# A change to a kernel

A Trainium2 kernel in raw Bass. Each change is traced through the code before it is run; then its result is given, and at the end why.

## The inputs

The reference program's inputs, by name, type and shape:

~~~text
x: float32 [32, 56, 128]
ctx_1024: float32 [32, 1500, 128]
L0_attn_Wq: float32 [128, 128]
L0_attn_Wkv: float32 [64, 128]
L0_attn_Wproj: float32 [128, 128]
L0_xattn_Wqkv: float32 [384, 128]
L0_xattn_Wout: float32 [128, 128]
L0_xattn_b_out: float32 [128]
L0_xattn_Wgate: float32 [128, 128]
L0_xattn_b_gate: float32 [128]
L0_xattn_gamma: float32 [128]
L0_xattn_beta: float32 [128]
L0_ffn_w_router: float32 [128, 8]
L0_ffn_b_router: float32 [8]
L0_ffn_w1: float32 [8, 128, 512]
L0_ffn_b1: float32 [8, 512]
L0_ffn_w2: float32 [8, 512, 128]
L0_ffn_b2: float32 [8, 128]
~~~

## The kernel

This version passes the check below. Parts that the changes do not touch are left out, as marked.

~~~python
from contextlib import ExitStack
import numpy as np
import concourse.bass as bass
from concourse import mybir
F32 = mybir.dt.float32
F32R = mybir.dt.float32r
U32 = mybir.dt.uint32
BF16 = mybir.dt.bfloat16
I32 = mybir.dt.int32
ALU = mybir.AluOpType
ACT = mybir.ActivationFunctionType
AX = mybir.AxisListType
B, T, D = 32, 56, 128
S = 1500
NH, HD = 16, 8
NKV = 4
N = B * T
TP = 2 * T
NT = N // TP
CH = 125
NC = S // CH
KB = 500
NB = S // KB
HQ = NH * T
NP = B // 2
HALF = HQ // 2
GH = 4
NG = NH // GH
GC = GH * T
VH = 2
NMX = HQ // 128
E, F, TOPK = 8, 512, 2
CAP = max(1, int(1.25 * N / E))
SLOTS = E * CAP
NQ = SLOTS // TP
FAR = 2 * SLOTS
FT = F // 128
EPS_LN = 1e-5
EPS_NORM = 1e-6
VW = HD + 1
VROW = NH * VW + 14
# ... lines 42 to 48 stand in the diff
CQ = NC // QC
BQ = NC // 4
W_COLS = [("qk", D + NKV * HD), ("v", NKV * HD), ("proj", D), ("xq", D), ("xqp", D), ("xk", D),
          ("xv", D), ("out", D), ("gate", D), ("gamma", 1), ("beta", 1), ("b_out", D), ("b_gate", D),
          ("router", E), ("b_router", E)]
C_COLS = [("ident", 128), ("causal", T), ("mask8", NH // 2), ("mask16", NH), ("mask4", GH), ("cosq", T), ("sinq", T),
          ("cosa", HD), ("sina", HD), ("before", TP), ("ones", TP), ("iota", E), ("slot", E),
          ("dest", TOPK * NT)]
def columns(cols):
    at, out = 0, {}
    for name, n in cols:
        out[name] = (at, at + n)
        at += n
    return out, at
W_AT, W_N = columns(W_COLS)
C_AT, C_N = columns(C_COLS)
def strided(ap, dims, off=0):
    return bass.AP(ap.tensor, ap.offset + off, [list(ap.ap[0])] + [list(d) for d in dims])
def positive(eng, sem, value):
    if not isinstance(value, int) or value > 0:
        eng.wait_ge(sem, value)
class Own:
    def __init__(self, eng, sem):
        self.eng, self.sem, self.n = eng, sem, 0
    def mark(self, ins):
        ins.then_inc(self.sem, 1)
        self.n += 1
    def settle(self):
        self.eng.wait_ge(self.sem, self.n)
    def link(self, ins):
        self.mark(ins)
        self.settle()
class Core:
    def __init__(self, nc, ctx):
        self.nc, self.ctx = nc, ctx
    def sb(self, name, shape, dt=F32):
        return self.ctx.enter_context(self.nc.sbuf_tensor(name, shape, dt))
    def sem(self, name):
        return self.ctx.enter_context(self.nc.semaphore(name))
def layernorm_dve(own, rows, src, dst, stats, mv, rstd, std_wanted, std_done, signal=None):
    for t in range(NT):
        own.mark(own.eng.bn_stats(stats[0:rows, t, :], src[0:rows, t, :]))
    own.settle()
    for t in range(NT):
        own.mark(own.eng.bn_aggr(mv[0:rows, t, :], stats[0:rows, t, :]))
    own.settle()
    own.eng.tensor_scalar(rstd[0:rows, 0, :], mv[0:rows, :, 1], EPS_LN, None, ALU.add).then_inc(std_wanted, 1)
    own.eng.wait_ge(std_done[0], std_done[1])
    own.link(own.eng.reciprocal(rstd[0:rows, 1, :], rstd[0:rows, 0, :]))
    for t in range(NT):
        ins = own.eng.tensor_scalar(dst[0:rows, t, :], src[0:rows, t, :], mv[0:rows, t, 0:1],
                                    rstd[0:rows, 1, t:t + 1], ALU.subtract, ALU.mult)
        if signal is None:
            own.mark(ins)
        else:
            ins.then_inc(signal, 1)
    if signal is None:
# ... lines 106 to 113 stand in the diff
    dve.wait_ge(at["stats_made"], NC * (n + 1))
    dve.tensor_tensor(d, stats[:, :, 1], stats[:, :, 4], ALU.subtract).then_inc(at["var_made"], 1)
    positive(dve, at["rstd_made"], RSTD_STEPS * n)
    dve.tensor_tensor(v, stats[:, :, 2], stats[:, :, 5], ALU.add).then_inc(at["var_made"], 1)
    dve.wait_ge(at["var_made"], done + 2)
    dve.scalar_tensor_tensor(out=d, in0=d, scalar=float(D // 4), in1=d, op0=ALU.mult, op1=ALU.mult)\
       .then_inc(at["var_made"], 1)
# ... lines 121 to 139 stand in the diff
        else:
            positive(pool, at["xn_made"], NC * n)
        pool.tensor_tensor(out, in0, in1, op).then_inc(at["rstd_made"], 1)
def normalise_chunk(act, at, n, half, c):
    if c == 0:
        act.wait_ge(at["rstd_made"], RSTD_STEPS * (n + 1))
    x = at["xin"][0:CH, half, c, :]
    act.activation(x, x, ACT.Identity, bias=at["shift"][:, c:c + 1], scale=at["rstd"][:, c:c + 1])\
       .then_inc(at["xn_made"], 1)
def self_attention(nc, psum, wt, ct, x1, xq_split, start, tables, ins):
    x_rows, x_cols, wpack, cpack, ctx_in, rope, hats, nodes = ins
    hat_dram, node_dram = tables
    W = lambda n: wt[:, W_AT[n][0]:W_AT[n][1]]
    C = lambda n: ct[:, C_AT[n][0]:C_AT[n][1]]
    ident = C("ident")
    NQK = D + NKV * HD
    NHK = NH + NKV
    GT = NT // NGRP
    GN = GT * TP
    LANE = NKV * VW
    with ExitStack() as ctx:
        k = Core(nc, ctx)
        xT = k.sb("a_xT", [128, N])
        xr = k.sb("a_xr", [TP, NT, D])
        qk = k.sb("a_qk", [TP, NGRP, GT, NQK])
        sq = k.sb("a_sq", [TP, NGRP, GT, NQK])
        t1 = k.sb("a_t1", [TP, 2, GT, NQK])
        t2 = k.sb("a_t2", [TP, 2, GT, NQK])
        nrm = k.sb("a_nrm", [TP, 3, NGRP, GT * NHK])
        vx = k.sb("a_vx", [128, NP, NKV, 32])
        qT = k.sb("a_qT", [128, 2, GN])
        kT = k.sb("a_kT", [128, 2, GN + 64 - T])
        qbd = k.sb("a_qbd", [128, 2, 2, NH // 2, T])
        prob = k.sb("a_prob", [128, 3, HQ])
        cr = k.sb("a_cr", [128, 128 + T], BF16)
        oAll = k.sb("a_o", [128, 2, GH, GN])
        rden = k.sb("a_rden", [TP, 2, 2 * GH * NKV])
        y = k.sb("a_y", [TP, 2, GT, D])
        yT = k.sb("a_yT", [128, GN])
# ... lines 179 to 185 left out
        stats = k.sb("a_stats", [TP, GT, 6])
# ... lines 187 to 208 left out
        res_made, var_made, dev_made, second_made, x1_made, xn_made = (
# ... lines 210 to 215 left out
        whole_made = k.sem("a_whole_made")
# ... lines 217 to 250 left out
        def _(pe):
# ... lines 252 to 300 left out
            def attend(m):
# ... lines 302 to 307 left out
                for r in range(2):
                    for j in range(NKV):
                        mm = pe.matmul(psum[32 * j:32 * j + 32, 4 + r, 0:GC], vx[64 * r:64 * r + T, m, j, :],
# ... lines 311 to 334 left out
            def turn_xn(g):
                pe.wait_ge(xn_made, GT * (g + 1))
# ... lines 337 to 397 left out
        def _(act):
            for g in range(NGRP):
                act.dma_start(xT[:, group(g)], x_cols[:, group(g)]).then_inc(got_x[g], 16)
            def evacuate(g):
# ... lines 402 to 408 left out
                for at in (0, 64):
                    act.copy(vx[at:at + T, GT * g:GT * g + GT, :, 0:HD],
# ... lines 411 to 417 left out
            def exponential(n):
# ... lines 419 to 421 left out
                act.activation(prob[:, n % 3, :].rearrange("p (a c) -> p a c", a=2),
                               psum[:, 2 * (n % 2):2 * (n % 2) + 2, 0:HALF], ACT.Exp,
                               scale=HD ** -0.5).then_inc(e_made, 1)
# ... lines 425 to 436 left out
            def second_norm(g):
# ... lines 438 to 441 left out
                for i in range(GT):
                    act.activation(xn[:, i, :], x1[:, GT * g + i, :], ACT.Identity, scale=second[:, g % 2, i:i + 1])\
                       .then_inc(xn_made, 1)
            def xnT_copy(g):
                act.wait_ge(xnT_made, g + 1)
                if g:
                    act.wait_ge(q_made, 2 * g)
                if g == 0:
                    act.wait_ge(got_w, 16)
                act.activation(xnT[:], psum[:, 7, 0:GN], ACT.Identity, bias=W("beta"), scale=W("gamma")).then_inc(xnT_out, 1)
            def high_part(g):
                act.wait_ge(q_summed, g + 1)
                act.copy(q_hi[:, group(g)], q_sum[:, g % 2, :]).then_inc(q_rounded, 1)
            def lengths(first, beyond):
                act.wait_ge(nrm_in, beyond)
                act.activation(nrm[:, 1, first:beyond, :], nrm[:, 0, first:beyond, :], ACT.Sqrt).then_inc(nrm_out, 1)
            evacuate(0)
            lengths(0, 1)
            evacuate(1)
            act.wait_ge(got_c, 16)
            act.copy(cr[:], ct[:, C_AT["ident"][0]:C_AT["causal"][1]]).then_inc(rounded, 1)
            evacuate(2)
            queries_out(0)
            evacuate(3)
            lengths(1, NGRP)
            for n in range(25):
                if n < NP:
                    exponential(n)
                if 1 <= n <= NP:
                    attended(n - 1)
                g, j = divmod(n, GT)
                if j == 2 and g + 1 < NGRP:
                    queries_out(g + 1)
                if n == 3:
                    act.wait_ge(table_got, 32)
                    act.copy(hatr[:], hat32[:]).then_inc(table_made, 1)
                if n == 7:
                    act.copy(noder[:].rearrange("p (c h t) -> p c h t", c=BQ, h=NH),
                             strided(node32[:], [[T, BQ], [0, NH], [1, T]])).then_inc(table_made, 1)
                if j == 2 and 1 <= g <= NGRP:
                    yT_copy(g - 1)
                if j == 0 and 2 <= g <= NGRP + 1:
                    second_norm(g - 2)
                if j == 2 and 2 <= g <= NGRP + 1:
# ... lines 486 to 493 stand in the diff
            high_part(NGRP - 1)
        @block.vector
        def _(dve):
            own = Own(dve, own_v)
            own.link(dve.memset(vx[:], 0.0))
            dve.memset(vx[:, :, :, HD:HD + 1], 1.0).then_inc(vx_ready, 1)
            dve.memset(kT[:, :, GN:], 0.0).then_inc(padded, 1)
            dve.wait_ge(got_c, 16)
            def turned_part(g):
                dve.wait_ge(qk_out, g + 1)
                if g >= 2:
                    dve.wait_ge(d_made, 2 * (g - 1))
                own.mark(dve.tensor_tensor(heads(t1, g % 2), heads(qk, g),
                                           strided(C("cosa")[0:TP], [[0, GT * NHK], [1, HD]]), ALU.mult))
            def squares(g):
                dve.wait_ge(sq_out, g + 1)
                dve.tensor_reduce(nrm[:, 0, g, :], heads(sq, g), AX.X, ALU.add).then_inc(nrm_in, 1)
            def both_parts(g):
                dve.wait_ge(sin_made, 2 * (g + 1))
                own.settle()
                own.mark(dve.tensor_tensor(flat(t1, g % 2), flat(t1, g % 2), flat(t2, g % 2), ALU.add))
            def inverse(first, beyond):
                dve.wait_ge(nrm_out, 1 if first == 0 else 2)
                own.link(dve.tensor_scalar(nrm[:, 2, first:beyond, :], nrm[:, 1, first:beyond, :], EPS_NORM, None,
                                           ALU.add))
                own.link(dve.reciprocal(nrm[:, 0, first:beyond, :], nrm[:, 2, first:beyond, :]))
            def unit(g):
                own.settle()
                dve.tensor_tensor(heads(t1, g % 2), heads(t1, g % 2), strided(nrm[:, 0, g, :], [[1, GT * NHK], [0, HD]]),
                                  ALU.mult).then_inc(qn_made, 1)
            def keys_out(g):
                dve.wait_ge(d_made, 2 * g + 2)
                if g >= 2:
                    dve.wait_ge(s_made, GT * (g - 1))
                dve.tensor_copy(kT[:, g % 2, 0:GN], psum[:, 7, 0:GN]).then_inc(kT_out, 1)
            def normalise(g):
                for a in range(2):
                    dve.wait_ge(turned, 2 * g + a + 1)
# ... lines 532 to 536 left out
                    dve.tensor_tensor(strided(y[:, g % 2, 2 * a:2 * a + 2, :], [[32, 2 * GH], [HD, NKV], [1, HD]]),
                                      strided(p, [[LANE, 2 * GH], [VW, NKV], [1, HD]]),
                                      strided(rden[:, a, :], [[NKV, 2 * GH], [1, NKV], [0, HD]]), ALU.mult)\
                       .then_inc(y_made, 1)
            def first_norm(g):
# ... lines 542 to 545 left out
                dve.tensor_tensor(res[:], psum[0:TP, 6, 0:GT * D].rearrange("p (t d) -> p t d", t=GT), xr[:, tiles, :],
                                  ALU.add).then_inc(res_made, 1)
# ... lines 548 to 551 left out
                for i in range(GT):
                    own.mark(dve.bn_stats(stats[:, i, :], res[:, i, :]))
                own.settle()
                for i in range(GT):
                    dve.bn_aggr(mv[:, i, :], stats[:, i, :]).then_inc(var_made, 1)
                dve.wait_ge(dev_made, g + 1)
                for i in range(GT):
                    dve.tensor_scalar(x1[:, GT * g + i, :], res[:, i, :], mv[:, i, 0:1], dev[:, g % 2, i:i + 1],
                                      ALU.subtract, ALU.mult).then_inc(x1_made, 1)
            def rotate_queries(g):
                for m, (tab, bank) in enumerate((("cosq", 7), ("sinq", 6))):
# ... lines 563 to 565 left out
                    dve.tensor_tensor(q_ab[:, m, :].rearrange("p (b q) -> p b q", q=T),
                                      psum[:, bank, 0:GN].rearrange("p (b q) -> p b q", q=T),
                                      strided(C(tab), [[0, 2 * GT], [1, T]]), ALU.mult).then_inc(q_rot, 1)
# ... lines 569 to 571 left out
                dve.tensor_tensor(q_sum[:, g % 2, :], q_ab[:, 0, :], q_ab[:, 1, :], ALU.add).then_inc(q_summed, 1)
# ... lines 573 to 581 left out
            inverse(0, 1)
            unit(0)
            for g in range(1, NGRP):
                squares(g)
                if g == 1:
                    turned_part(1)
                    both_parts(1)
                    keys_out(0)
            inverse(1, NGRP)
            unit(1)
            turned_part(2)
            both_parts(2)
            unit(2)
            keys_out(1)
            turned_part(3)
            both_parts(3)
            unit(3)
            normalise(0)
            keys_out(2)
            first_norm(0)
            normalise(1)
            keys_out(3)
            first_norm(1)
            rotate_queries(0)
            low_part(0)
            dve.wait_ge(start["ctx_got"][0], CTX_GOT)
            for c in range(NC):
                dve.bn_stats(start["stats"][:, c, :], start["xin"][0:CH, 0, c, :]).then_inc(start["stats_made"], 1)
            variance(dve, start, 0)
            normalise(2)
            first_norm(2)
            rotate_queries(1)
            low_part(1)
            normalise(3)
            first_norm(3)
            rotate_queries(2)
            low_part(2)
            rotate_queries(3)
            low_part(3)
# ... lines 621 to 627 stand in the diff
            pool.wait_ge(got_c, 16)
            own = Own(pool, own_p)
            def deviations(g):
                var, r, s2 = mv[:, :, 1], dev[:, g % 2, :], second[:, g % 2, :]
                a, b = work[:, 0, :], work[:, 1, :]
                if g == 0:
                    pool.wait_ge(known_made, 2)
                if g >= 2:
                    pool.wait_ge(xn_made, GT * (g - 1))
                pool.wait_ge(var_made, GT * (g + 1))
                own.link(pool.tensor_tensor(a, var, known[:, 0, :], ALU.add))
                pool.tensor_tensor(r, a, known[:, 1, :], ALU.pow).then_inc(dev_made, 1)
                pool.wait_ge(dev_made, g + 1)
                own.link(pool.tensor_tensor(a, var, r, ALU.mult))
                own.link(pool.tensor_tensor(b, a, r, ALU.mult))
                own.link(pool.tensor_tensor(a, b, known[:, 0, :], ALU.add))
                pool.tensor_tensor(s2, a, known[:, 1, :], ALU.pow).then_inc(second_made, 1)
            def swapped(g):
                pool.wait_ge(qk_out, g + 1)
                for a in range(2):
                    lo, hi = 4 * a, 4 - 4 * a
                    pool.tensor_tensor(heads(t2, g % 2)[:, :, lo:lo + 4], heads(qk, g)[:, :, hi:hi + 4],
                                       strided(C("sina")[0:TP], [[0, GT * NHK], [1, 4]], lo), ALU.mult)\
                        .then_inc(sin_made, 1)
            swapped(0)
            swapped(1)
            for n in range(NP):
                g, i = divmod(n, GT)
                if i == 0:
                    pool.wait_ge(qT_out, g + 1)
                if n >= 2:
                    pool.wait_ge(s_made, n - 1)
                at = 2 * i * T
                pool.tensor_tensor(qbd[:, n % 2, :, :, :],
                                   strided(qT[:, g % 2, at:at + TP], [[T, 2], [0, NH // 2], [1, T]]),
                                   strided(C("mask8"), [[0, 2], [1, NH // 2], [0, T]]), ALU.mult).then_inc(spread, 1)
                if n in (1, 3):
                    if n == 3:
                        pool.wait_ge(qn_made, 2)
                    else:
                        pool.wait_ge(qn_made, 1)
                    swapped(2 + n // 2)
                if n in (9, 13):
# ... lines 671 to 677 stand in the diff
    C = lambda n: ct[:, C_AT[n][0]:C_AT[n][1]]
    ident = C("ident")
    NVG = NH // VH
    OC = VH * T
    with ExitStack() as ctx:
        k = Core(nc, ctx)
        xin, tab, vx, qh, ctx_got, tab_got = (start[n] for n in ("xin", "tab", "vx", "qh", "ctx_got", "tab_got"))
        stats = start["stats"]
        stats_made, rstd_made, xn_made = (start[n] for n in ("stats_made", "rstd_made", "xn_made"))
        W = lambda n: wt[:, W_AT[n][0]:W_AT[n][1]]
        xT = k.sb("b_xT", [128, 2, S])
        kt = k.sb("b_kt", [128, NB, 2, KB])
        khi = k.sb("b_khi", [128, 2, S], F32R)
        klo = k.sb("b_klo", [128, 2, S], F32R)
        stack = k.sb("b_stack", [128, 2, NG, S], F32R)
        qs = k.sb("b_qs", [96, 2, NG, T])
        qstack = k.sb("b_qstack", [97 + 2 * HAT, 2, QC, NG, GC], F32R)
        qmax = k.sb("b_qmax", [128, 2, NH, T], F32R)
        prob = k.sb("b_prob", [CH, 4, HQ])
        mx = k.sb("b_mx", [128, NMX, NB])
        mx1 = k.sb("b_mx1", [128, NMX])
        mneg = k.sb("b_mneg", [NMX, 128], F32R)
        o_sb = k.sb("b_o", [128, 2 * VH, 2, T])
        q_got = [k.sem("b_q_even"), k.sem("b_q_odd")]
        stack_got = [k.sem("b_stack_even"), k.sem("b_stack_odd")]
        m_got = [k.sem("b_m_even"), k.sem("b_m_odd")]
        o_put = k.sem("b_o_put")
        bias_got = [[k.sem(f"b_bias_{b}_{j}") for j in range(QC)] for b in ("even", "odd")]
        hat_put = k.sem("b_hat_put")
        xT_made, xT_out, k_made, k_rot, k_crossed, k_turned, k_sum, k_hi, k_split = (
            k.sem("b_xT_made"), k.sem("b_xT_out"), k.sem("b_k_made"), k.sem("b_k_rot"), k.sem("b_k_crossed"),
            k.sem("b_k_turned"), k.sem("b_k_sum"), k.sem("b_k_hi"), k.sem("b_k_split"))
        v_made, v_out = k.sem("b_v_made"), k.sem("b_v_out")
        qm_made, qk_made = k.sem("b_qm_made"), k.sem("b_qk_made")
        g_made, g_red, g_max, gT_made, m_made = (k.sem("b_g_made"), k.sem("b_g_red"), k.sem("b_g_max"),
                                                 k.sem("b_gT_made"), k.sem("b_m_made"))
        s_made, e_made, pv_made, o_out = k.sem("b_s_made"), k.sem("b_e_made"), k.sem("b_pv_made"), k.sem("b_o_out")
        block = ctx.enter_context(nc.Block())
# ... lines 716 to 731 left out
        def later(i, n):
            return live(i, n) and (not isinstance(i, int) or n > 0)
        def seq(i, n):
            return 2 * i + n
        def pair(i, n):
            return i + n // 2
        def units(p, c):
            n, at = (p + 2, c - UNIT_AT) if c >= UNIT_AT else (p + 1, c + NC - UNIT_AT)
            return n, range(sum(UNITS[:at]), sum(UNITS[:at + 1]))
        @block.sync
        def _(sp):
# ... lines 743 to 753 left out
            def next_context(i, n, r):
                positive(sp, xT_made, NB * (seq(i, n) - 2) + r + 1)
                piece = slice(PIECE * r, PIECE * (r + 1))
                sp.dma_start(xin[:, n % 2, piece, :], ctx_in[seq(i, n), :, piece]).then_inc(ctx_got[n % 2], 16)
            def next_queries(i, n):
                positive(sp, qk_made, QC * (seq(i, n) - 1))
# ... lines 760 to 762 left out
            def stack_keys(i, n, g):
                if g == 0:
                    sp.wait_ge(k_split, NB * (seq(i, n) + 1))
                    positive(sp, s_made, NC * (seq(i, n) - 1))
# ... lines 767 to 777 left out
            def period(i, p):
                for c in range(NC):
                    if live(i, p) and (c + QC < NC or live(i, p + 2)):
                        sp.wait_ge(s_made, NC * seq(i, p) + c + 1)
                        bias(p, (c + QC) % NC)
# ... lines 783 to 796 left out
        def _(pe):
            def values(i, n, c):
                positive(pe, e_made, NC * seq(i, n) + c + 1)
                if c == 0:
                    pe.wait_ge(v_out, NB * (seq(i, n) + 1))
                    positive(pe, o_out, seq(i, n))
                for half in range(NVG // 4):
                    for j in range(4):
                        g = 2 * j + half
                        mm = pe.matmul(psum[32 * j:32 * j + 32, BV, half * OC:(half + 1) * OC],
                                       vx[:, n % 2, c, VH * VW * g:VH * VW * g + 32],
                                       prob[:, c % 4, OC * g:OC * (g + 1)],
                                       start=(c == 0 and half == 0), stop=(c == NC - 1), skip_group_check=True)
                mm.then_inc(pv_made, 1)
            def scores(i, n, c):
# ... lines 812 to 818 left out
                positive(pe, e_made, NC * seq(i, n) + c - 1)
                for g in range(NG):
                    mm = pe.matmul(psum[0:CH, 2 * (c % 2) + g // 2, GC * (g % 2):GC * (g % 2 + 1)],
                                   stack[0:97 + 2 * HAT, n % 2, g, c * CH:(c + 1) * CH],
                                   qstack[:, n % 2, c % QC, g, :], start=True, stop=True)
                mm.then_inc(s_made, 1)
            def turn(i, n, r):
                pe.wait_ge(xn_made, NC * seq(i, n) + PIECE * (r + 1))
                if r == 0:
                    positive(pe, k_crossed, NB * seq(i, n))
                else:
                    pe.wait_ge(xT_out, NB * seq(i, n) + r)
                for c in range(PIECE):
                    mm = pe.transpose(psum[:, BX, c * CH:(c + 1) * CH], xin[0:CH, n % 2, PIECE * r + c, :],
                                      ident[0:CH, 0:CH])
                mm.then_inc(xT_made, 1)
            def keys(i, n, r):
                if r == 0:
                    pe.wait_ge(xT_out, NB * (seq(i, n) + 1))
                if r == 1:
                    positive(pe, v_out, NB * seq(i, n))
                if r == 2:
                    positive(pe, m_made, seq(i, n))
# ... lines 842 to 845 left out
            def vals(i, n, r):
# ... lines 847 to 850 left out
                for c in range(PIECE):
                    at = (PIECE * r + c) * CH
                    mm = pe.matmul(psum[0:CH, BX, c * D:(c + 1) * D], xT[:, n % 2, at:at + CH], W("xv"),
                                   start=True, stop=True)
                mm.then_inc(v_made, 1)
            def maxima(i, n, j):
# ... lines 857 to 861 left out
                positive(pe, g_red, NU * seq(i, n) + j - 1)
# ... lines 863 to 865 left out
            def period(i, p):
                for c in range(NC):
# ... lines 868 to 877 left out
                        turn(i, p + 3, c - 9)
                    if c == 6 and live(i, p + 1):
                        pe.wait_ge(g_max, seq(i, p + 1) + 1)
                        if live(i, p + 2):
                            pe.wait_ge(k_crossed, NB * seq(i, p + 2) + 2)
                        else:
                            pe.wait_ge(v_out, NB * (seq(i, p + 1) + 1))
                        pe.transpose(psum[0:NMX, BX, 0:128], mx1[:], ident).then_inc(gT_made, 1)
                    for j in js[1:]:
                        if live(i, n):
                            maxima(i, n, j)
                    for d in (2, 1):
                        if c == 0 and live(i, p - 1):
                            values(i, p - 1, NC - d)
                        if c and c % 2 == 0 and live(i, p):
                            values(i, p, c - d)
            periods(pe, period)
            values(0, B - 1, NC - 2)
            values(0, B - 1, NC - 1)
        @block.scalar
        def _(act):
            def out(i, n):
                act.wait_ge(pv_made, NC * (seq(i, n) + 1))
                if n % 2 == 0:
                    positive(act, o_put, 16 * pair(i, n))
                act.copy(o_sb[:, :, n % 2, :], psum[:, BV, 0:2 * OC].rearrange("p (c t) -> p c t", t=T))\
                   .then_inc(o_out, 1)
            def round_keys(i, n, r):
                act.wait_ge(k_sum, NB * seq(i, n) + r + 1)
                if r == 0:
                    positive(act, stack_got[n % 2], 16 * 3 * NG * pair(i, n))
                    positive(act, g_made, NU * (seq(i, n) - 1))
                act.copy(khi[:, n % 2, r * KB:(r + 1) * KB], kt[:, r, 0, :]).then_inc(k_hi, 1)
            NORM_AT = (2, 4, 4, 5, 5, 6, 6, 7, 8, 8, 9, 10)
            def period(i, p):
                for c in range(NC):
                    if live(i, p):
                        act.wait_ge(s_made, NC * seq(i, p) + c + 1)
# ... lines 916 to 923 stand in the diff
                        r, n = c - 1, p + 1
                        act.wait_ge(v_made, NB * seq(i, n) + r + 1)
                        if r == 0:
                            positive(act, pv_made, NC * (seq(i, n) - 1))
                        act.copy(vx[:, n % 2, PIECE * r:PIECE * (r + 1), 0:NH * VW]
                                 .rearrange("p c (h d) -> p c h d", h=NH)[:, :, :, 0:HD],
                                 psum[0:CH, BX, 0:512].rearrange("p (c h d) -> p c h d", c=PIECE, h=NH))\
                           .then_inc(v_out, 1)
                    if c >= 9 and live(i, p + 3):
                        r, n = c - 9, p + 3
                        act.wait_ge(xT_made, NB * seq(i, n) + r + 1)
                        if r == 0:
                            positive(act, v_made, NB * (seq(i, n) - 1))
                            positive(act, k_made, NB * (seq(i, n) - 1))
                        act.activation(xT[:, n % 2, r * KB:(r + 1) * KB], psum[:, BX, 0:KB], ACT.Identity,
                                       bias=W("beta"), scale=W("gamma")).then_inc(xT_out, 1)
                    for t in range(NC):
                        if NORM_AT[t] == c and later(i, p + 3):
                            normalise_chunk(act, start, seq(i, p + 3), (p + 3) % 2, t)
                    if c in (3, 7, 11) and live(i, p + 2):
                        round_keys(i, p + 2, c // 4)
            periods(act, period)
            out(0, B - 1)
        @block.vector
        def _(dve):
            partner = [f // HD * HD + (f % HD + HD // 2) % HD for f in range(32)]
            def reduce(i, n, j):
                r, m = divmod(j, NMX)
                dve.wait_ge(g_made, NU * seq(i, n) + j + 1)
                if j == 0:
                    positive(dve, g_max, seq(i, n))
                dve.tensor_reduce(mx[:, m, r:r + 1], psum[:, BK + (seq(0, n) * NU + j) % 2, 0:KB], AX.X, ALU.max)\
                   .then_inc(g_red, 1)
            def rotate(i, n, r):
                t, rope = kt[:, r, :, :], tab[:, :, r * KB:(r + 1) * KB]
                dve.wait_ge(k_made, NB * seq(i, n) + r + 1)
                positive(dve, k_split, NB * (seq(i, n) - 1) + r + 1)
                dve.tensor_tensor(t[:, 0, :], psum[:, BX, 0:KB], rope[:, 0, :], ALU.mult).then_inc(k_rot, 1)
                dve.stream_shuffle(mask=partner, out=t[:, 1, :], in_=psum[:, BX, 0:KB]).then_inc(k_crossed, 1)
            def statistics(i, n, first):
                if first == 0:
                    dve.wait_ge(ctx_got[n % 2], CTX_GOT * (pair(i, n) + 1))
                    positive(dve, rstd_made, RSTD_STEPS * seq(i, n))
                for c in (first, first + 1):
                    dve.bn_stats(stats[:, c, :], xin[0:CH, n % 2, c, :]).then_inc(stats_made, 1)
            def negate(i, n):
                dve.wait_ge(gT_made, seq(i, n) + 1)
                positive(dve, m_got[(n - 1) % 2], 16 * QC * (pair(i, n - 1) + 1))
                dve.tensor_scalar(mneg[:], psum[0:NMX, BX, 0:128], -1.0, None, ALU.mult)\
                   .then_inc(m_made, 1)
            STATS_AT = (3, 5, 6, 7, 9, 10)
            def period(i, p):
                for c in range(NC):
# ... lines 977 to 987 left out
                    if c in STATS_AT and later(i, p + 4):
                        statistics(i, p + 4, 2 * STATS_AT.index(c))
                    if c == 11 and later(i, p + 4):
# ... lines 991 to 994 left out
        def _(pool):
            mask4 = C("mask4")
            def spread_max(i, n):
                positive(pool, g_made, NU * (seq(i, n) - 1))
                at = seq(i, n) * T
                pool.tensor_tensor(qmax[:, n % 2, :, :], strided(qh[:, bass.ds(at, T)].bitcast(F32), [[0, NH], [1, T]]),
                                   strided(C("mask16"), [[1, NH], [0, T]]), ALU.mult).then_inc(qm_made, 1)
            def spread(i, n, j):
                if j == 0:
                    positive(pool, s_made, NC * (seq(i, n) - 1))
                    pool.wait_ge(q_got[n % 2], 48 * (pair(i, n) + 1))
                pool.tensor_tensor(qstack[0:96, n % 2, j, :, :].rearrange("p g (h q) -> p g h q", h=GH),
                                   strided(qs[:, n % 2, :, :], [[T, NG], [0, GH], [1, T]]),
                                   strided(mask4[0:96], [[0, NG], [1, GH], [0, T]]), ALU.mult).then_inc(qk_made, 1)
            def add_turned(i, n, r):
                t = kt[:, r, :, :]
                pool.wait_ge(k_crossed, NB * seq(i, n) + r + 1)
                pool.tensor_tensor(t[:, 1, :], t[:, 1, :], tab[:, 1, r * KB:(r + 1) * KB], ALU.mult)\
                    .then_inc(k_turned, 1)
                pool.wait_ge(k_turned, NB * seq(i, n) + r + 1)
                pool.tensor_tensor(t[:, 0, :], t[:, 0, :], t[:, 1, :], ALU.add).then_inc(k_sum, 1)
# ... lines 1016 to 1020 left out
            def period(i, p):
                if live(i, p + 1):
                    low_keys(i, p + 1, 2)
                if later(i, p + 3):
# ... lines 1025 to 1041 left out
def mix_and_experts(nc, psum, wt, ct, x1, o_dram, queue, made, ins, out):
# ... lines 1043 to 1050 left out
    with ExitStack() as ctx:
# ... lines 1052 to 1060 left out
        stats = k.sb("c_stats", [TP, NT, 6])
        rstd = k.sb("c_rstd", [TP, 2, NT])
# ... lines 1063 to 1170 left out
        def _(pe):
# ... lines 1172 to 1226 left out
            for e in range(E + 1):
# ... lines 1228 to 1231 left out
                whole = e - 1 if e < E else E
                if e == E:
                    pe.wait_ge(z_out, E)
                elif whole > 0:
                    pe.wait_ge(z_out, whole)
                while whole > 0 and turned < NQ and (turned // 4 + 1) * 4 * TP <= whole * CAP:
# ... lines 1238 to 1246 left out
        def _(act):
# ... lines 1248 to 1257 left out
            act.activation(rstd[:, 0, :], rstd[:, 0, :], ACT.Sqrt).then_inc(std_out, 1)
            evacuate(x2T_made, x2T_out, x2T)
            act.wait_ge(e_in, 1)
            act.activation(rt[:, 1, :, :], rt[:, 0, :, :], ACT.Exp).then_inc(e_out, 1)
# ... lines 1262 to 1275 left out
            def finish(n):
                act.wait_ge(shifted, n + 1)
                for t in range(4 * n, 4 * n + 4):
                    act.activation(gated[:, t, :], y[:, t, :], ACT.Identity, bias=col[:, 0, t:t + 1],
                                   scale=rstd[:, 1, t:t + 1]).then_inc(fin, 1)
            for n in range(4):
                act.wait_ge(std_in, 2 + n)
                act.activation(rstd[:, 0, 4 * n:4 * n + 4], rstd[:, 0, 4 * n:4 * n + 4], ACT.Sqrt).then_inc(std_out, 1)
# ... lines 1284 to 1287 left out
        def _(dve):
# ... lines 1289 to 1292 left out
            for t in range(NT):
# ... lines 1294 to 1297 left out
                dve.tensor_tensor(strided(att[:, t, :], [[4 * HD, 4], [HD, 4], [1, HD]]),
                                  strided(p, [[32, 4], [128, 4], [1, HD]]),
                                  strided(rden[:, t % 2, :], [[4, 4], [1, 4], [0, HD]]), ALU.mult)\
# ... lines 1301 to 1304 left out
            for n in range(4):
                dve.wait_ge(w_made, n + 1)
                dve.tensor_tensor(four(gated, n), bank4(n), strided(W("b_out")[0:TP], [[0, 4], [1, D]]),
                                  ALU.add).then_inc(a_out, 4)
            for n in range(4):
                dve.wait_ge(g_made, n + 1)
                dve.tensor_tensor(four(x2, n), bank4(n), rows("b_gate"), ALU.add).then_inc(g_out, 1)
            dve.wait_ge(sig_out, 1)
            dve.wait_ge(less_made, 1)
            own.link(dve.tensor_tensor(gated[:], gated[:], x2[:], ALU.mult))
            own.link(dve.scalar_tensor_tensor(out=gated[:], in0=x1[:], scalar=2.0, in1=gated[:],
                                              op0=ALU.mult, op1=ALU.add))
            layernorm_dve(own, TP, gated, x2, stats, mv, rstd, std_in, (std_out, 1), x2_made)
            dve.wait_ge(l_made, 1)
            own.link(dve.tensor_tensor(rt[:, 3, :, :], psum[0:TP, 0, 0:NT * E].rearrange("p (t e) -> p t e", e=E),
                                       strided(W("b_router")[0:TP], [[0, NT], [1, E]]), ALU.add))
# ... lines 1321 to 1324 left out
            own.link(dve.tensor_reduce(col[:, 0, :], rt[:, 1, :, :], AX.X, ALU.add))
            own.link(dve.reciprocal(col[:, 1, :], col[:, 0, :]))
            own.link(dve.tensor_tensor(rt[:, 1, :, :], rt[:, 1, :, :], spread(1), ALU.mult))
# ... lines 1328 to 1339 left out
            dve.tensor_tensor(rt[:, 2, :, :], rt[:, 6, :, :], rt[:, 7, :, :], ALU.add).then_inc(sel_made, 1)
# ... lines 1341 to 1343 left out
            for t in range(1, NT):
                own.link(dve.tensor_tensor(rt[:, 3, t, :], rt[:, 3, t - 1, :], rt[:, 4, t - 1, :], ALU.add))
            own.link(dve.tensor_tensor(rt[:, 4, :, :], psum[0:TP, 1, 0:NT * E].rearrange("p (t e) -> p t e", e=E),
                                       rt[:, 3, :, :], ALU.add))
            own.link(dve.tensor_scalar(rt[:, 0, :, :], rt[:, 4, :, :], float(CAP), float(FAR), ALU.is_ge, ALU.mult))
            own.link(dve.tensor_tensor(rt[:, 0, :, :], rt[:, 0, :, :], rt[:, 4, :, :], ALU.add))
            own.link(dve.tensor_tensor(rt[:, 0, :, :], rt[:, 0, :, :], strided(C("slot")[0:TP], [[0, NT], [1, E]]),
                                       ALU.add))
            for n in range(TOPK):
                own.mark(dve.tensor_tensor(rt[:, 2 + n, :, :], rt[:, 0, :, :], rt[:, 6 + n, :, :], ALU.mult))
            own.settle()
            own.link(dve.tensor_reduce(rowf[:], rt[:, 2:4, :, :], AX.X, ALU.add))
            dve.tensor_copy(row[:], rowf[:]).then_inc(rows_made, 1)
            own.link(dve.scalar_tensor_tensor(out=rt[:, 4, :, :], in0=rt[:, 4, :, :], scalar=float(CAP),
                                              in1=rt[:, 1, :, :], op0=ALU.is_lt, op1=ALU.mult))
            for n in range(TOPK):
                own.mark(dve.tensor_tensor(rt[:, 2 + n, :, :], rt[:, 4, :, :], rt[:, 6 + n, :, :], ALU.mult))
            own.settle()
            own.link(dve.tensor_reduce(wk[:], rt[:, 2:4, :, :], AX.X, ALU.add))
            own.link(dve.tensor_tensor(col[:, 0, :], wk[:, 0, :], wk[:, 1, :], ALU.add))
            own.link(dve.tensor_scalar(col[:, 1, :], col[:, 0, :], 1e-6, None, ALU.max))
            own.link(dve.reciprocal(col[:, 0, :], col[:, 1, :]))
            own.link(dve.tensor_tensor(wk[:], wk[:], strided(col[:, 0, :], [[0, TOPK], [1, NT]]), ALU.mult))
            def expert_out(e):
                dve.wait_ge(z_made, e + 1)
                dve.tensor_scalar(obT[:, e * CAP:(e + 1) * CAP], psum[:, 4 + e % 2, 0:CAP], b2s[:, e:e + 1], None,
                                  ALU.add).then_inc(z_out, 1)
# ... lines 1371 to 1384 left out
            for n in range(done, NQ // 4):
                rows_out(n)
            def finish(n):
                q = slice(4 * n, 4 * n + 4)
                dve.wait_ge(std_out, 2 + n)
                own.link(dve.reciprocal(rstd[:, 1, q], rstd[:, 0, q]))
                dve.scalar_tensor_tensor(out=col[:, 0, q], in0=mv[:, q, 0], scalar=-1.0, in1=rstd[:, 1, q],
                                         op0=ALU.mult, op1=ALU.mult).then_inc(shifted, 1)
            for n in range(4):
                tiles = range(4 * n, 4 * n + 4)
                dve.wait_ge(got[n], 16 * TOPK)
                for c in range(TOPK):
                    for t in tiles:
                        own.mark(dve.scalar_tensor_tensor(out=y[:, t, :], in0=picked[:, c, t, :],
                                                          scalar=wk[:, c, t:t + 1],
                                                          in1=x2[:, t, :] if c == 0 else y[:, t, :],
                                                          op0=ALU.mult, op1=ALU.add))
                    own.settle()
                for t in tiles:
                    own.mark(dve.bn_stats(stats[:, t, :], y[:, t, :]))
                own.settle()
                for t in tiles:
                    own.mark(dve.bn_aggr(mv[:, t, :], stats[:, t, :]))
                own.settle()
                dve.tensor_scalar(rstd[:, 0, 4 * n:4 * n + 4], mv[:, 4 * n:4 * n + 4, 1], EPS_LN, None, ALU.add)\
                   .then_inc(std_in, 1)
                if n >= 1:
                    finish(n - 1)
            finish(3)
def decoder_layer(nc, x_rows, x_cols, ctx_in, wpack, cpack, rope, hats, nodes, w1, b1, w2, b2, out):
    xq_split = nc.dram_tensor("xq_split", [2, B, 32, NG, T], F32, kind="Internal").ap()
    node_dram = nc.dram_tensor("bias_nodes", [128, BQ * HQ], F32, kind="Internal").ap()
    o_dram = nc.dram_tensor("o_sums", [NT, 128, 2 * VH, 2, T], F32, kind="Internal").ap()
    queue = nc.dram_tensor("queue", [SLOTS, D + 1], F32, kind="Internal").ap()
    made = nc.dram_tensor("made", [TOPK * N, D], F32, kind="Internal").ap()
    with ExitStack() as ctx:
        k = Core(nc, ctx)
        psum = ctx.enter_context(nc.psum_tensor("psum", [128, 8, 512], F32))
        wt = k.sb("wt", [128, W_N])
# ... lines 1424 to 1430 stand in the diff
            start[name] = k.sb("ctx_" + name, [CH, NC] + {"stats": [6]}.get(name, []))
        for name in CONTEXT_SIGNALS:
            start[name] = k.sem("ctx_" + name)
        hat_dram = nc.dram_tensor("bias_hats", [1 + 2 * HAT, S], F32, kind="Internal").ap()
        self_attention(nc, psum, wt, ct, x1, xq_split, start, (hat_dram, node_dram),
                       (x_rows, x_cols, wpack, cpack, ctx_in, rope, hats, nodes))
        cross_attention(nc, psum, wt, ct, xq_split, (hat_dram, node_dram), o_dram, start, ctx_in)
        mix_and_experts(nc, psum, wt, ct, x1, o_dram, queue, made, (w1, b1, w2, b2), out)
def resize_weights(n_in, n_out):
    step = n_in / n_out
    at = (np.arange(n_out) + 0.5) * step - 0.5
    w = np.maximum(0.0, 1.0 - np.abs(at[None, :] - np.arange(n_in)[:, None]) / max(step, 1.0))
    return w / w.sum(0, keepdims=True)
def rotary(positions, width):
    half = width // 2
    inv = (np.float32(1.0) / np.float32(10000.0) ** (np.arange(0, width, 2, dtype=np.float32) / np.float32(width)))
    ang = (np.arange(positions, dtype=np.float32)[:, None] * inv[None, :].astype(np.float32)).astype(np.float32)
    cos, sin = np.cos(ang.astype(np.float64)), np.sin(ang.astype(np.float64))
    return np.concatenate([cos, cos], 1), np.concatenate([-sin, sin], 1), half
def half_precision_pair(a):
    a = a.astype(np.float32)
    bits = a.view(np.uint32).astype(np.uint64)
    hi = ((bits + 0x800) & 0xFFFFF000).astype(np.uint32).view(np.float32)
    return hi, (a - hi).astype(np.float32)
def constants():
    c = np.zeros((128, C_N), np.float32)
    def put(name, a):
        lo, _ = C_AT[name]
        c[:a.shape[0], lo:lo + a.shape[1]] = a
    p = np.arange(128)
    put("ident", np.eye(128))
    put("mask16", (p[:, None] // HD == np.arange(NH)[None, :]) * 1.0)
    put("mask8", (p[:, None] % 64 // HD == np.arange(NH // 2)[None, :]) * 1.0)
    put("mask4", ((p[:, None] % 32) // HD == np.arange(GH)[None, :]) * 1.0)
    cq, sq, _ = rotary(T, HD)
    put("cosq", cq[:, p % HD].T * HD ** -0.5)
    put("sinq", sq[:, p % HD].T * HD ** -0.5)
    t = np.arange(T)
# ... lines 1469 to 1483 left out
    whole = 2 * S // 4
    hat = np.rint(resize_weights(BIAS_LEN, S) * whole)
    base = (bias.astype(np.float64) @ resize_weights(BIAS_LEN, T)) / whole
# ... lines 1487 to 1490 left out
    for n in range(NC):
        cols = slice(n * CH, (n + 1) * CH)
        touched = np.nonzero(hat[:, cols].sum(1))[0]
        assert len(touched) <= HAT
        for r, j in enumerate(touched):
# ... lines 1496 to 1499 left out
def kernel(x, ctx_1024, L0_attn_Wq, L0_attn_Wkv, L0_attn_Wproj, L0_xattn_Wqkv, L0_xattn_Wout, L0_xattn_b_out,
# ... lines 1501 to 1517 left out
    arrays = {
        "x_rows": x, "x_cols": x.T, "ctx_in": np.pad(a["ctx_1024"].reshape(B, NC, CH, D).transpose(0, 2, 1, 3), ((0, 0), (0, 128 - CH), (0, 0), (0, 0))), "wpack": wpack, "cpack": cpack, "rope": rope,
# ... lines 1520 to 1532 left out
~~~

## The check

Each version is built for the chip and then run in the instruction-level simulator with its race detector on. The run must end, and the outputs must be finite and agree with the reference within bounds. A version can fail by a data race, a semaphore race, a deadlock, NaN or inf, wrong values, a read of memory that it has not written, or a refusal by the build. The simulator fills memory that was never written with NaN and refuses most reads of bytes that still belong to an earlier tile.

## Change 1, to the kernel above

~~~diff
--- before.py
+++ after.py
@@ -42,7 +42,7 @@
 NGRP = 4
 BARRED = 1024
 VAR_STEPS = 4
-RSTD_STEPS = 8
+RSTD_STEPS = 5
 BIAS_LEN = 128
 HAT = 13
 QC = 3
@@ -106,8 +106,8 @@
         own.settle()
 PIECE = NC // NB
 CTX_GOT = 16 * NB
-CONTEXT_ARRAYS = ("stats", "apart", "square", "mean", "guess", "newton", "rstd", "shift")
-CONTEXT_SIGNALS = ("stats_made", "var_made", "guess_made", "rstd_made", "xn_made")
+CONTEXT_ARRAYS = ("stats", "apart", "square", "mean", "scaled", "rstd", "shift")
+CONTEXT_SIGNALS = ("stats_made", "var_made", "rstd_made", "xn_made")
 def variance(dve, at, n):
     stats, d, v = at["stats"], at["apart"][:], at["square"][:]
     done = VAR_STEPS * n
@@ -121,19 +121,13 @@
     dve.wait_ge(at["var_made"], done + 3)
     dve.scalar_tensor_tensor(out=v, in0=v, scalar=float(D * EPS_LN), in1=d, op0=ALU.add, op1=ALU.add)\
        .then_inc(at["var_made"], 1)
-def guess(act, at, n):
-    act.wait_ge(at["var_made"], VAR_STEPS * (n + 1))
-    positive(act, at["rstd_made"], RSTD_STEPS * n)
-    act.activation(at["guess"][:], at["square"][:], ACT.Ln, scale=1.0 / D).then_inc(at["guess_made"], 1)
-    act.wait_ge(at["guess_made"], 2 * n + 1)
-    act.activation(at["guess"][:], at["guess"][:], ACT.Exp, scale=-0.5).then_inc(at["guess_made"], 1)
 def inverse_deviation(pool, at, n):
-    y, v, a, mean, rstd, shift = (at[m][:] for m in ("guess", "square", "newton", "mean", "rstd", "shift"))
-    low, one_half, minus = (at["whole"][:, m, :] for m in range(3))
-    pool.wait_ge(at["guess_made"], 2 * (n + 1))
-    steps = ((a, y, y, ALU.mult), (a, a, v, ALU.mult), (a, a, low, ALU.mult), (a, a, one_half, ALU.add),
-             (rstd, y, a, ALU.mult), (mean, at["stats"][:, :, 1], at["stats"][:, :, 4], ALU.add),
-             (mean, mean, minus, ALU.mult), (shift, mean, rstd, ALU.mult))
+    scaled, v, mean, rstd, shift = (at[m][:] for m in ("scaled", "square", "mean", "rstd", "shift"))
+    share, minus_half = (at["whole"][:, m, :] for m in range(2))
+    pool.wait_ge(at["var_made"], VAR_STEPS * (n + 1))
+    steps = ((scaled, v, share, ALU.mult), (rstd, scaled, minus_half, ALU.pow),
+             (mean, at["stats"][:, :, 1], at["stats"][:, :, 4], ALU.add),
+             (mean, mean, minus_half, ALU.mult), (shift, mean, rstd, ALU.mult))
     for step, (out, in0, in1, op) in enumerate(steps):
         if step:
             pool.wait_ge(at["rstd_made"], RSTD_STEPS * n + step)
@@ -486,8 +480,6 @@
                     xnT_copy(g - 2)
                 if j == 1 and 3 <= g <= NGRP + 2:
                     high_part(g - 3)
-                if n == 21:
-                    guess(act, start, 0)
                 if n == 23:
                     for c in range(NC):
                         normalise_chunk(act, start, 0, 0, c)
@@ -621,7 +613,7 @@
         @block.gpsimd
         def _(pool):
             pool.memset(start["vx"][:], 1.0)
-            for m, value in enumerate((-0.5 / D, 1.5, -0.5)):
+            for m, value in enumerate((1.0 / D, -0.5)):
                 pool.memset(start["whole"][:, m, :], value).then_inc(whole_made, 1)
             for m, value in enumerate((EPS_LN, -0.5)):
                 pool.memset(known[:, m, :], value).then_inc(known_made, 1)
@@ -671,7 +663,7 @@
                     deviations((n - 9) // 4)
             deviations(2)
             deviations(3)
-            pool.wait_ge(whole_made, 3)
+            pool.wait_ge(whole_made, 2)
             inverse_deviation(pool, start, 0)
 def cross_attention(nc, psum, wt, ct, xq_split, tables, o_dram, start, ctx_in):
     hat_dram, node_dram = tables
@@ -916,8 +908,6 @@
                         positive(act, pv_made, NC * seq(i, p) + c - 3)
                         act.activation(prob[:, c % 4, :].rearrange("p (a c) -> p a c", a=2),
                                        psum[0:CH, 2 * (c % 2):2 * (c % 2) + 2, 0:HALF], ACT.Exp).then_inc(e_made, 1)
-                    if c == 0 and later(i, p + 3):
-                        guess(act, start, seq(i, p + 3))
                     if c == 1 and live(i, p - 1):
                         out(i, p - 1)
                     if 1 <= c <= 3 and live(i, p + 1):
@@ -1424,7 +1414,7 @@
         ct = k.sb("ct", [128, C_N])
         x1 = k.sb("x1", [TP, NT, D])
         start = {"xin": k.sb("xin", [128, 2, NC, D]), "tab": k.sb("tab", [128, 2, S]),
-                 "vx": k.sb("cross_vx", [CH, 2, NC, VROW]), "whole": k.sb("whole", [CH, 3, NC]),
+                 "vx": k.sb("cross_vx", [CH, 2, NC, VROW]), "whole": k.sb("whole", [CH, 2, NC]),
                  "qh": k.sb("q_high", [128, N], F32R),
                  "ctx_got": [k.sem("ctx_even"), k.sem("ctx_odd")], "tab_got": k.sem("tab_got")}
         for name in CONTEXT_ARRAYS:
~~~

### Trace

1. Hunks, in order.
- `RSTD_STEPS` goes from 8 to 5. It scales waits on `rstd_made` in `variance`, `statistics`, `normalise_chunk` and `inverse_deviation`.
- `CONTEXT_ARRAYS` drops `guess` and `newton` and adds `scaled`. `CONTEXT_SIGNALS` drops `guess_made`.
- `guess` (ACT, Ln then Exp) is removed. `inverse_deviation` (Pool) now waits on `var_made` and runs five `tensor_tensor` steps, one of them `pow`.
- The call at `n == 21` in `self_attention` is gone.
- The `whole` memsets go from three values to `(1.0 / D, -0.5)`, and the wait on `whole_made` goes from 3 to 2.
- The call at `c == 0` in the cross ACT period is gone.
- `whole` shrinks from `[CH, 3, NC]` to `[CH, 2, NC]`.

2. Does the tuple hold exactly five entries? They are `scaled`, `rstd`, `mean`, `mean` and `shift`, each with `.then_inc(at["rstd_made"], 1)`. For n = 0, step 0 has no wait of its own in the loop, and steps 1 to 4 wait for 1, 2, 3 and 4; the total ends at 5. For n = 1, step 0 waits `xn_made >= 12`, steps 1 to 4 wait for 6 to 9, and the total ends at 10. For the last, n = B - 1 = 31, the steps wait for 156 to 159 and end at 160. `normalise_chunk` waits `RSTD_STEPS * (n + 1)`, that is 5, 10, ..., 160. The constant matches the count.

3. Is each Pool result complete before the next Pool step reads it? Step 1 reads `scaled` after waiting 5n + 1, which is step 0's completion. Step 3 updates `mean` in place after 5n + 3, so step 2 has finished. Step 4 reads `mean` and `rstd` after 5n + 4, with both complete. Every read-after-write is covered by a completion semaphore, so the question of what Pool queue order alone would give does not arise.

4. Step 0 reads `square`, and the old intermediary is gone. `pool.wait_ge(at["var_made"], VAR_STEPS * (n + 1))` needs 4 at n = 0 and 8 at n = 1. `variance` makes four increments: `d`, `v`, then `d` again after `done + 2`, then `v` again after `done + 3`. The fourth is the final write of `square`, so the wait for 4(n + 1) covers it.

5. Can that wait be met by an increment of the following round? The first `variance` increment of round n + 1 comes after `stats_made >= NC * (n + 2)`. Those statistics begin in `statistics`, whose first call for that item has `positive(dve, rstd_made, RSTD_STEPS * seq(i, n))`, that is 5(n + 1) for item n + 1. Pool reaches 5(n + 1) only after passing its `var_made` wait. The next increments therefore lie behind the wait.

6. Does Pool read `stats` safely at step 2? The DVE passed `stats_made >= NC * (n + 1)` before issuing the subtraction that increments `var_made`, so all 12 `bn_stats` results are complete when Pool goes on. The overwrite of `stats` for item n + 1 waits for 5(n + 1), which includes step 2. For item 1 that is 5, the whole of item 0. Both directions hold.

7. Overwriting `square`: the `v` addition of `variance(n)` follows `positive(dve, at["rstd_made"], RSTD_STEPS * n)`, and Pool's read of item n - 1 was its first step. `apart` is touched by the DVE only, apart from nothing on Pool, and the previous round's last read of it incremented `var_made`, on which Pool and then the `rstd_made` wait in `statistics`, ahead of the overwrite, depend.

8. Overwriting `scaled`, `rstd`, `mean` and `shift`: for n > 0, step 0 waits `xn_made >= 12n`. The ACT issues those chunks after `rstd_made >= 5n`, so all earlier Pool steps are complete and all ACT reads of `rstd` and `shift` are over. At n = 0 nothing precedes. Nobody but Pool touches `scaled`; it is allocated through `CONTEXT_ARRAYS` as `[CH, NC]` and first written in step 0.

9. Which orderings did ACT lose with `guess`? It had waited on `var_made` and on the previous `rstd_made`. `normalise_chunk` writes `xin` in place, which `bn_stats` reads. Its wait on 5(n + 1) leads through Pool's last step to `var_made`, then to `stats_made` and the DVE's `ctx_got` wait. The DMA arrival and the DVE reads both stay ahead of the ACT write. Other printed ACT writes name their own waits: `prob` has `pv_made`, `vx` has `v_made` and `pv_made`, `xT` has `v_made` and `k_made`, `khi` has `k_sum`, `stack_got` and `g_made`.

10. What did Pool lose by no longer waiting on ACT? `spread` has `s_made` and `q_got`, `spread_max` has `g_made`, and `add_turned` has `k_crossed` and `k_turned`. None leans on `guess_made`. The bodies at 1016 to 1020 and 1025 to 1041 are left out, so `low_keys` cannot be examined there; nothing printed ties it to that signal.

11. Can ACT or Pool block for ever? In self-attention, Pool finishes `deviations(3)`, waits `whole_made >= 2` (two memsets) and `var_made >= 4`, which the DVE supplies before `normalise(2)`. ACT waits for 5 at n = 23; `second_norm(3)` at n = 20 already needs Pool's `deviations(3)`, and nothing between there and `inverse_deviation` needs ACT at n = 23. In the cross periods, Pool's wait for `var_made` was formerly a prerequisite of `guess`, so the new dependency is a subset of the old path. ACT normalises item p + 3 at c = 2 and later, while its DVE variance belongs to the end of the preceding period (`later(i, p + 4)` at c = 11; the call itself is in the left-out lines). No cycle appears.

12. Values. `bn_stats` gives two halves of 64. `variance` forms v = M2a + M2b + 32(ma - mb)² + D·eps, which is D(var + eps). Times 1/128 gives var + eps, and to the power -0.5 gives the reciprocal deviation. `eps` keeps the base positive, so no NaN comes from `pow`. The mean sum times -0.5 is minus the mean, and `shift` is minus mean times `rstd`. `Identity` with that scale and bias normalises correctly. Old Newton constants -0.5/D and 1.5 have no remaining printed reader.

13. Legality. `pow` by Pool `tensor_tensor` on fp32 SBUF tensors appears in `deviations` in the same form, with a memset tensor as exponent. All operands here are `[125, 12]` fp32 in SBUF, `stats[:, :, 1]` being a strided view used before. `whole[:, 0, :]` and `whole[:, 1, :]` are both within two rows and both written. PSUM is untouched. As the Trainium skill's GPSIMD reference states, each core works on its own sixteen partitions in ordinary elementwise work, and these steps cross none. Space shrinks: two `[CH, NC]` arrays go, one comes, and `whole` loses a row.

14. Weighing. The riskiest new access is Pool's read of `square` straight after the DVE's last write, closed by `pool.wait_ge(at["var_made"], VAR_STEPS * (n + 1))`; the reuse side is closed by the `rstd_made` waits in `variance` and `statistics`. No fault was found. The residual doubt is an unseen reader of `guess_made` or `whole_made`. The forecast is a pass.

Verdict before the run: it passes the check (chance of passing: 93 in 100).

### Result

The version passed the check. It also gave the right result on a Trainium2 chip.

## Why change 1 passed

A near version deadlocked:

~~~text
DeadlockException: Deadlock detected!
simulate(): machine quiescent with 17 timeline(s) still parked — deadlock:
  core 0 I-1169: parked on SemWait { wait: SyncWait { sync_type: semaphore, id: 156, ant_name: Some("a_q_rounded"), wait_mode: sem_ge_imm, wait_value: Some(4), wait_reg: None }, receive_overhead_ns: 11 }
  core 0 I-1279: parked on SemWait { wait: SyncWait { sync_type: semaphore, id: 160, ant_name: Some("a_whole_made"), wait_mode: sem_ge_imm, wait_value: Some(3), wait_reg: None }, receive_overhead_ns: 8 }
[cut]
~~~

From that version to this one:

~~~diff
--- before.py
+++ after.py
@@ -664,5 +664,5 @@
             deviations(2)
             deviations(3)
-            pool.wait_ge(whole_made, 3)
+            pool.wait_ge(whole_made, 2)
             inverse_deviation(pool, start, 0)
 def cross_attention(nc, psum, wt, ct, xq_split, tables, o_dram, start, ctx_in):
~~~

The change could break most easily where a count and its producer stand apart. The loop over `(1.0 / D, -0.5)` runs `pool.memset(start["whole"][:, m, :], value).then_inc(whole_made, 1)` twice, so `whole_made` ends at 2. `pool.wait_ge(whole_made, 2)` waits for exactly that, and both constant rows are written before `inverse_deviation` reads them.

The near version kept the 3 of the old three-value loop. Its message shows I-1279 parked on `a_whole_made` with value 3, which no printed increment can supply. Pool then never reaches `inverse_deviation`. ACT, at `n == 23`, waits in `normalise_chunk` for `rstd_made` of 5, so `high_part(NGRP - 1)` after its loop never runs. I-1169 waits for `a_q_rounded` of 4 and is likely the consumer of that fourth rounding.

The other count agrees too: `steps` has five entries and `RSTD_STEPS = 5`, while Pool now takes `square` directly after `pool.wait_ge(at["var_made"], VAR_STEPS * (n + 1))`, the fourth increment of `variance`. The rule comes from the code and the message, and the Trainium skill's page on debugging hangs lists unsatisfiable semaphore waits as a cause: a wait value must be reachable by the increments that exist.

The trace in hindsight. The forecast was right. Step 11 decided the case the near version turns on, with `whole_made >= 2` (two memsets); steps 2 and 4 settled the counts for `rstd_made` and `var_made`. Recounted, 5 at n = 0, 10 at n = 1 and 160 at n = 31 hold. Step 14 ranked the read of `square` as the riskiest access and only mentioned `whole_made` as a doubt. Step 10 could not examine `low_keys`, and step 11 left the call of `variance` in the cross periods unseen. The simulator pass settles the doubt about an unseen reader of `guess_made` for that run, and the correct chip result is reported separately.

To carry over. When a change shortens a loop whose instructions each increment a semaphore, recount the increments and compare every wait on that semaphore, including one in a distant hunk, with the new total.
